# Adaptive-layernorm block: gated symmetric-score attention, then a gated ReLU feed-forward layer

A Trainium2 kernel in Tile, and a series of changes to it. Each change is traced through the code, then its result is given.

The kernel handles 8 batches of 1024 rows as 16 groups of 512 query rows. A prologue loads the weights, computes modulation rows and columns from `wm` tiles, splits the matmul operands into high and low float32r parts, and carries group (0, 0) through attention. The loop over `q` then runs the feed-forward matmuls of one group beside the softmax and attention of the next and the scores of the one after; 26 of the 56 off-diagonal 128 by 128 score blocks of each batch are PE transposes of their mirror blocks, since the score matrix is symmetric. PE writes "acc", "tr" and "y" banks in PSUM, ScalarE does activations and high parts, VectorE does reductions and evacuations, and GpSimd does SBUF elementwise work. `manual_schedule` keeps these four engines in code order, and the remaining order comes from tracked accesses and from the slots of each tag, which a tile holds from its first write until its last access.

## The reference

~~~python
import numpy as np
import jax
import jax.numpy as jnp
def _softmax(x, axis=-1):
    return jax.nn.softmax(x, axis=axis)
def _gelu(x):
    return jax.nn.gelu(x, approximate=True)
def _silu(x):
    return jax.nn.silu(x)
def _sigmoid(x):
    return jax.nn.sigmoid(x)
def _layernorm(x, axis=-1, eps=1e-05):
    m = jnp.mean(x, axis=axis, keepdims=True)
    v = jnp.var(x, axis=axis, keepdims=True)
    return (x - m) / jnp.sqrt(v + eps)
def _scatter_add(tgt, idx, src, axis=0):
    return tgt.at[idx].add(src)
def _segment_sum(src, seg, n):
    return jax.ops.segment_sum(src, seg, n)
kernel_name = 'mk_adaln_d1_jaxref_r4_e0b12a'
def setup_inputs(seed: int=0):
    np.random.seed(seed)
    _w = jnp.asarray
    def _L0_attn_setup():
        import jax, jax.numpy as jnp
        import numpy as np
        key = jax.random.key(seed)
        k1, k2, k3 = jax.random.split(key, 3)
        N, S, D = (8, 512, 256)
        x = jax.random.normal(k1, (N, S, D), dtype=jnp.float32)
        std = np.sqrt(2.0 / D).astype(np.float32)
        w_lhs = jax.random.normal(k2, (1, 1, D), dtype=jnp.float32) * std
        w_rhs = jax.random.normal(k3, (1, 1, D), dtype=jnp.float32) * std
        return {'x': x, 'w_lhs': w_lhs, 'w_rhs': w_rhs}
    _L0_attn_in = _L0_attn_setup()
    def _L0_ffn_setup():
        import jax, jax.numpy as jnp
        import numpy as np
        HIDDEN = 256
        INTER = 1024
        key = jax.random.key(seed)
        k1, k2, k3, k4, k5 = jax.random.split(key, 5)
        hidden_states = jax.random.normal(k1, (4, 512, HIDDEN), dtype=jnp.float32)
        W1 = jax.random.normal(k2, (HIDDEN, INTER), dtype=jnp.float32) * (1.0 / np.sqrt(HIDDEN))
        b1 = jax.random.normal(k3, (INTER,), dtype=jnp.float32) * 0.02
        W2 = jax.random.normal(k4, (INTER, HIDDEN), dtype=jnp.float32) * (1.0 / np.sqrt(INTER))
        b2 = jax.random.normal(k5, (HIDDEN,), dtype=jnp.float32) * 0.02
        return {'hidden_states': hidden_states, 'W1': W1, 'b1': b1, 'W2': W2, 'b2': b2}
    _L0_ffn_in = _L0_ffn_setup()
    _L0_c = _w((lambda *s: np.random.randn(*s).astype(np.float32) * 0.05)(8, 256))
    _L0_wmod = _w((lambda *s: np.random.randn(*s).astype(np.float32) * 0.05)(256, 6 * 256) * 256 ** (-0.5))
    _d = {'L0_attn_x': _L0_attn_in['x'], 'L0_attn_w_lhs': _L0_attn_in['w_lhs'], 'L0_attn_w_rhs': _L0_attn_in['w_rhs'], 'L0_ffn_W1': _L0_ffn_in['W1'], 'L0_ffn_b1': _L0_ffn_in['b1'], 'L0_ffn_W2': _L0_ffn_in['W2'], 'L0_ffn_b2': _L0_ffn_in['b2'], 'L0_c': _L0_c, 'L0_wmod': _L0_wmod}
    _x0 = _d['L0_attn_x']
    _d['L0_attn_x'] = jax.random.normal(jax.random.fold_in(jax.random.key(seed), 1), (8, 1024, 256), dtype=_x0.dtype)
    del _x0
    return _d
def reference(L0_attn_x, L0_attn_w_lhs, L0_attn_w_rhs, L0_ffn_W1, L0_ffn_b1, L0_ffn_W2, L0_ffn_b2, L0_c, L0_wmod):
    def _L0_attn_ref(x, w_lhs, w_rhs):
        import jax, jax.numpy as jnp
        import numpy as np
        lhs = x * w_lhs
        rhs = x * w_rhs
        scores = jnp.einsum('nsd,ntd->nst', lhs, rhs)
        attn = jax.nn.softmax(scores, axis=2)
        return jnp.einsum('nst,ntd->nsd', attn, x)
    def _L0_ffn_ref(hidden_states, W1, b1, W2, b2):
        import jax, jax.numpy as jnp
        import numpy as np
        HIDDEN = 256
        INTER = 1024
        h = jax.nn.relu(jnp.einsum('bsh,hi->bsi', hidden_states, W1) + b1)
        return jnp.einsum('bsi,ih->bsh', h, W2) + b2
    x = L0_attn_x
    mod = (_silu(L0_c) @ L0_wmod).reshape(L0_c.shape[0], 6, 1, -1)
    sa, ca, ga, sb, cb, gb = (mod[:, 0], mod[:, 1], mod[:, 2], mod[:, 3], mod[:, 4], mod[:, 5])
    ga = (2 * (ga >= 0) - 1) * jnp.maximum(jnp.abs(ga), 0.25)
    gb = (2 * (gb >= 0) - 1) * jnp.maximum(jnp.abs(gb), 0.25)
    h = _layernorm(x, axis=-1) * (1 + ca) + sa
    x = x + ga * _L0_attn_ref(h, L0_attn_w_lhs, L0_attn_w_rhs)
    h = _layernorm(x, axis=-1) * (1 + cb) + sb
    x = x + gb * _L0_ffn_ref(h, L0_ffn_W1, L0_ffn_b1, L0_ffn_W2, L0_ffn_b2)
    return x
_drawn_inputs = setup_inputs
def setup_inputs(seed=0):
    import zlib
    import numpy as np
    out = dict(_drawn_inputs(seed))
    spreads = {}
    factors = {'L0_attn_w_lhs': 8.0, 'L0_attn_w_rhs': 8.0, 'L0_ffn_b1': 8.0, 'L0_ffn_b2': 8.0}
    for name, (base, spread) in spreads.items():
        noise = np.random.default_rng([zlib.crc32(name.encode()), seed]).standard_normal(out[name].shape)
        drawn = base * np.exp(spread * noise) if base else spread * noise
        out[name] = jnp.asarray(drawn.astype(out[name].dtype))
    for name, factor in factors.items():
        out[name] = (out[name] * factor).astype(out[name].dtype)
    return out
~~~

## The kernel

This version passes the check below.

~~~python
from contextlib import ExitStack
import concourse.bass as bass
import concourse.tile as tile
from concourse import bass_isa, mybir
from concourse.bass import ds, ts
from concourse.masks import make_identity
from concourse._compat import with_exitstack
F32 = mybir.dt.float32
F32R = mybir.dt.float32r
AF = mybir.ActivationFunctionType
ALU = mybir.AluOpType
AX = mybir.AxisListType
PSUM = bass.MemoryType.PSUM
P = 128
EPS = 1e-5
GATE_MIN = 0.25
@with_exitstack
def adaln_block_kernel(
    ctx: ExitStack,
    tc: tile.TileContext,
    x: bass.AP,
    w_lhs: bass.AP,
    w_rhs: bass.AP,
    W1: bass.AP,
    b1: bass.AP,
    W2: bass.AP,
    b2: bass.AP,
    c: bass.AP,
    wmod: bass.AP,
    out: bass.AP,
):
    nc = tc.nc
    B, S, D = x.shape
    INTER = W1.shape[1]
    ND = D // P
    NI = INTER // P
    H = 512
    NH = S // H
    TH = H // P
    NT = S // P
    G = B * NH
    HW = D + 2
    const = ctx.enter_context(tc.tile_pool(name="const", bufs=1))
    sb = ctx.enter_context(tc.tile_pool(name="sb", bufs=2))
    ps = ctx.enter_context(tc.tile_pool(name="ps", bufs=2, space=PSUM))
    dram = ctx.enter_context(tc.tile_pool(name="dram", bufs=1, space=bass.MemoryType.DRAM))
    def bank(tag, name, bufs):
        return ps.tile([P, H], F32, tag=tag, name=name, bufs=bufs)
    def acc_bank(name):
        return bank("acc", name, 4)
    def tr_bank(name):
        return bank("tr", name, 2)
    def s_tile(name):
        return sb.tile([P, H], F32, tag="s", name=name, bufs=12)
    def row_tile(name):
        return sb.tile([P, D], F32, tag="row", name=name, bufs=4)
    c_sb = row_tile("c_sb")[:B]
    nc.sync.dma_start(out=c_sb, in_=c)
    NV = NI + 2 * ND
    vecs = const.tile([NV, P], F32, name="vecs")
    nc.scalar.dma_start(out=vecs[0:NI, :], in_=b1.rearrange("(k p) -> k p", p=P))
    nc.scalar.dma_start(
        out=vecs[NI : NI + ND, :], in_=w_lhs.rearrange("a b (k p) -> (a b k) p", p=P)
    )
    nc.scalar.dma_start(
        out=vecs[NI + ND : NV, :], in_=w_rhs.rearrange("a b (k p) -> (a b k) p", p=P)
    )
    wm = {}
    def load_wm(n, eng):
        for k in range(ND):
            wm[k, n] = s_tile(f"wm_{k}_{n}")
            eng.dma_start(out=wm[k, n], in_=wmod[ts(k, P), ts(n, H)])
    load_wm(0, nc.sync)
    xl_t = {}
    def load_x(b, g):
        t = sb.tile([P, TH, D], F32, tag="xl", name=f"xl_{b}_{g}", bufs=4)
        nc.sync.dma_start(
            out=t, in_=x[b, ds(g * H, H), :].rearrange("(t p) d -> p t d", p=P)
        )
        xl_t[b, g] = t
    load_x(0, 0)
    load_x(0, 1)
    w1_t, w2_t = {}, {}
    def load_w1():
        for k in range(ND):
            for j in range(INTER // H):
                t = sb.tile([P, H], F32, tag=f"f{'hl'[j]}", name=f"w1s_{k}_{j}", bufs=3)
                nc.sync.dma_start(out=t, in_=W1[ts(k, P), ts(j, H)])
                w1_t[k, j] = t
    def load_w2():
        for j in range(2):
            t = sb.tile([P, NI // 2, D], F32, tag="xl", name=f"w2s_{j}", bufs=4)
            nc.sync.dma_start(
                out=t,
                in_=W2[ds(j * INTER // 2, INTER // 2), :].rearrange("(i p) d -> p i d", p=P),
            )
            w2_t[j] = t
    load_w1()
    load_wm(1, nc.sync)
    load_wm(2, nc.sync)
    b2_sb = row_tile("b2_sb")[:B]
    nc.sync.dma_start(out=b2_sb, in_=b2.partition_broadcast(B))
    load_w2()
    ident = const.tile([P, P], F32, name="ident")
    make_identity(nc, ident)
    neghalf = const.tile([P, TH], F32, name="neghalf")
    nc.gpsimd.memset(neghalf, -0.5)
    pt = tr_bank("pt_c")
    for k in range(ND):
        nc.tensor.transpose(pt[:, ts(k, B)], c_sb[:, ts(k, P)], ident[:B, :B])
    nc.tensor.transpose(pt[:, ds(ND * B, NV)], vecs, ident[:NV, :NV])
    scT = const.tile([P, ND, B], F32, name="scT")
    cT, sT = pt[:, : ND * B], scT.rearrange("p k b -> p (k b)")
    nc.scalar.activation(sT, cT, AF.Exp, scale=-1.0)
    nc.vector.tensor_scalar(sT, sT, 1.0, None, ALU.add)
    nc.vector.reciprocal(sT, sT)
    nc.vector.tensor_tensor(sT, cT, sT, ALU.mult)
    cols = const.tile([P, NV], F32, name="cols")
    nc.vector.tensor_copy(cols, pt[:, ds(ND * B, NV)])
    b1_col = lambda i: cols[:, i : i + 1]
    wl_col = lambda k: cols[:, NI + k : NI + k + 1]
    wr_col = lambda k: cols[:, NI + ND + k : NI + ND + k + 1]
    colmod = const.tile([P, 2 * 2 * ND, B], F32, name="colmod")
    def mod_cols(which):
        pc = tr_bank(f"pmc_{which}")
        for j in range(2):
            for k2 in range(ND):
                at = (3 * which + j) * D + k2 * P
                for k in range(ND):
                    nc.tensor.matmul(
                        pc[:, ts(j * ND + k2, B)],
                        lhsT=wm[k, at // H][:, ds(at % H, P)],
                        rhs=scT[:, k, :],
                        start=(k == 0),
                        stop=(k == ND - 1),
                    )
        v = lambda j: colmod[:, ds((2 * which + j) * ND, ND), :].rearrange("p k b -> p (k b)")
        nc.vector.tensor_copy(v(0), pc[:, : ND * B])
        nc.vector.tensor_scalar(v(1), pc[:, ds(ND * B, ND * B)], 1.0, None, ALU.add)
    def shift_col(which, k, b):
        return colmod[:, 2 * which * ND + k, b : b + 1]
    def scale_col(which, k, b):
        return colmod[:, (2 * which + 1) * ND + k, b : b + 1]
    rows_d = dram.tile([4, B, D], F32, name="rows_d")
    mod_t = {}
    def mod_rows(s0, n):
        pm = acc_bank(f"pm_{s0}")[:B, : n * D]
        at = s0 * D
        for k in range(ND):
            nc.tensor.matmul(
                pm, lhsT=scT[:, k, :], rhs=wm[k, at // H][:, ds(at % H, n * D)],
                start=(k == 0), stop=(k == ND - 1),
            )
        for j in range(n):
            m = sb.tile([P, D], F32, tag="x2", name=f"mod_{s0 + j}", bufs=9)[:B]
            nc.scalar.copy(m, pm[:, ts(j, D)])
            mod_t[s0 + j] = m
    def gate(s):
        v = mod_t[s]
        sign = row_tile(f"sign_{s}")[:B]
        nc.vector.tensor_scalar(sign, v, 0.0, 2.0, ALU.is_ge, ALU.mult)
        nc.vector.tensor_scalar(sign, sign, -1.0, None, ALU.add)
        nc.vector.scalar_tensor_tensor(v, v, -1.0, v, ALU.mult, ALU.max)
        nc.vector.scalar_tensor_tensor(v, v, GATE_MIN, sign, ALU.max, ALU.mult)
    def store_rows():
        sa, ca, ga, gb = (mod_t[s] for s in (0, 1, 2, 5))
        nc.gpsimd.tensor_scalar(ca, ca, 1.0, None, ALU.add)
        nc.gpsimd.tensor_tensor(ca, ca, ga, ALU.mult)
        nc.sync.dma_start(out=rows_d[0], in_=ca)
        nc.gpsimd.tensor_tensor(sa, sa, ga, ALU.mult)
        nc.sync.dma_start(out=rows_d[1], in_=sa)
        nc.sync.dma_start(out=rows_d[2], in_=gb)
        nc.gpsimd.tensor_tensor(b2_sb, b2_sb, gb, ALU.mult)
        nc.sync.dma_start(out=rows_d[3], in_=b2_sb)
    rows_t = {}
    GATE_A, SHIFT_A, GATE_B, BIAS_B = range(4)
    def load_rows(b):
        for s in range(4):
            t = sb.tile([P, D], F32, tag=f"r{s}", name=f"r{s}_{b}", bufs=2)
            nc.sync.dma_start(out=t, in_=rows_d[s, b : b + 1].partition_broadcast(P))
            rows_t[b, s] = t
    w1h = const.tile([P, ND, INTER], F32R, name="w1h")
    w1l = const.tile([P, ND, INTER], F32R, name="w1l")
    w2h = const.tile([P, NI, D], F32R, name="w2h")
    w2l = const.tile([P, NI, D], F32R, name="w2l")
    def split(hi, lo, src, eng=nc.vector):
        nc.scalar.copy(hi, src)
        eng.tensor_tensor(lo, src, hi.bitcast(F32), ALU.subtract)
    def split_w1():
        for j in range(INTER // H):
            for k in range(ND):
                split(w1h[:, k, ts(j, H)], w1l[:, k, ts(j, H)], w1_t[k, j], nc.gpsimd)
    def split_w2():
        flat = lambda v: v.rearrange("p i d -> p (i d)")
        for j in range(NI // 2):
            sl = lambda w: flat(w[:, ts(j, 2), :])
            src = flat(w2_t[j // 2][:, ts(j % 2, 2), :])
            split(sl(w2h), sl(w2l), src, nc.gpsimd)
    def norm_stats(mv, src, name):
        st = sb.tile([P, nc.vector.BN_STATS_DIM], F32, tag="st", name=f"st_{name}", bufs=4)
        nc.vector.bn_stats(st, src)
        nc.vector.bn_aggr(mv, st)
    def rstd_of(r, var, n):
        nc.vector.tensor_scalar(r, var, EPS, None, ALU.add)
        nc.gpsimd.tensor_tensor(r, r, neghalf[:, :n], ALU.pow)
    hh = [const.tile([P, HW], F32R, name=f"hh_{t}") for t in range(NT)]
    hl = [const.tile([P, D], F32R, name=f"hl_{t}") for t in range(NT)]
    for t in range(NT):
        nc.gpsimd.memset(hh[t][:, D:HW].bitcast(F32), 1.0)
    T_t, st_t = {}, {}
    def ln1_stats(b, g, tiles=range(TH)):
        if (b, g) not in st_t:
            mv = sb.tile([P, TH, 2], F32, tag="mva", name=f"mva_{b}_{g}")
            r = sb.tile([P, TH], F32, tag="ra", name=f"ra_{b}_{g}")
            st_t[b, g] = (mv, r)
        for t in tiles:
            norm_stats(st_t[b, g][0][:, t, :], xl_t[b, g][:, t, :], f"a{b}_{g}_{t}")
    def ln1_rstd(b, g):
        mv, r = st_t[b, g]
        rstd_of(r, mv[:, :, 1], TH)
    def ln1_apply(b, g, t):
        mv, r = st_t[b, g]
        v = xl_t[b, g][:, t, :]
        nc.vector.tensor_scalar(
            v, v, mv[:, t, 0:1], r[:, t : t + 1], ALU.subtract, ALU.mult
        )
    def transpose_h(b, g, k):
        h = xl_t[b, g]
        if k == 0:
            for n in ("lh", "ll", "rh", "rl"):
                T_t[n, b, g] = sb.tile(
                    [P, ND, H], F32R, tag=f"{n}{g}", name=f"{n}_{b}_{g}", bufs=1
                )
        pt = tr_bank(f"pth_{b}_{g}_{k}")
        for t in range(TH):
            nc.tensor.transpose(pt[:, ts(t, P)], h[:, t, ts(k, P)], ident)
        nc.scalar.activation(
            pt, pt, AF.Identity, bias=shift_col(0, k, b), scale=scale_col(0, k, b)
        )
        for n, w in (("l", wl_col(k)), ("r", wr_col(k))):
            nc.scalar.activation(T_t[n + "h", b, g][:, k, :], pt, AF.Copy, scale=w)
        T_t[b, g, k] = pt
    def transpose_h_low(b, g, k):
        pt = T_t[b, g, k]
        for n, w in (("l", wl_col(k)), ("r", wr_col(k))):
            hi, lo = T_t[n + "h", b, g][:, k, :], T_t[n + "l", b, g][:, k, :]
            nc.vector.scalar_tensor_tensor(
                lo, pt, w, hi.bitcast(F32), ALU.mult, ALU.subtract
            )
    def split_h(b, t):
        src = xl_t[b, t // TH][:, t % TH, :]
        split(hh[t][:, :D], hl[t], src, nc.gpsimd)
    S_t, M_t = {}, {}
    LOWEST = -3.4028234663852886e38
    zeros = const.tile([P, H], F32, name="zeros")
    nc.gpsimd.memset(zeros, 0.0)
    def put(b, g, j, c0, src, part):
        n = src.shape[1]
        if (b, g, j) not in S_t:
            S_t[b, g, j] = s_tile(f"s_{b}_{g}_{j}")
        if b not in M_t:
            M_t[b] = sb.tile([P, NT, 3], F32, tag="m", name=f"m_{b}", bufs=2)
            nc.gpsimd.memset(M_t[b], LOWEST)
        nc.vector.tensor_tensor_reduce(
            S_t[b, g, j][:, ds(c0, n)], src, zeros[:, :n], 1.0, LOWEST,
            ALU.add, ALU.max, M_t[b][:, j, part : part + 1],
        )
    def score_rows(b, gt, i, gs, c0):
        pa = acc_bank(f"ps_{b}_{gt}_{i}_{gs}")
        o = pa[:, c0:H]
        n = 0
        for k in range(ND):
            for wn, mn in (("rh", "lh"), ("rh", "ll"), ("rl", "lh")):
                nc.tensor.matmul(
                    o,
                    lhsT=T_t[wn, b, gt][:, k, ts(i, P)],
                    rhs=T_t[mn, b, gs][:, k, c0:H],
                    start=(n == 0),
                    stop=(n == 3 * ND - 1),
                )
                n += 1
        return o
    def mirror(bank_of, name, src, c0, n, dst, part):
        pt = bank_of(f"{name}_{c0}")
        for q in range(n):
            nc.tensor.transpose(pt[:, ts(q, P)], S_t[src[q]][:, ts(c0, P)], ident)
        put(*dst, 0, pt[:, : n * P], part)
    def scores(b, g):
        base = g * TH
        def direct(gt, i, c0):
            put(b, g, gt * TH + i, c0, score_rows(b, gt, i, g, c0), 0 if gt == g else 2)
        D_ = [lambda i=i: direct(g, i, min(i, TH - 2) * P) for i in range(TH)]
        diag = [(b, g, base + q) for q in range(TH)]
        M_ = [
            lambda i=i: mirror(
                tr_bank, f"pts_{b}_{g}", diag, i, min(i, TH - 2), (b, g, base + i), 1
            )
            for i in range(1, TH)
        ]
        if g == 1:
            return D_, M_, [], []
        E_ = [lambda i=i: direct(1, i, 0) for i in range(TH)]
        below = [(b, 0, TH + q) for q in range(TH)]
        Z_ = [
            lambda i=i: mirror(acc_bank, f"ptq_{b}", below, i, TH, (b, 1, i), 2)
            for i in range(TH)
        ]
        return D_, M_, E_, Z_
    def column_max(b, g):
        mc = sb.tile([P, TH], F32, tag="mc", name=f"mc_{b}_{g}", bufs=2)
        nc.vector.tensor_reduce(mc, M_t[b][:, ts(g, TH), :], AX.X, ALU.max)
        M_t[b, g, "c"] = mc
    def spread_max(b, g):
        mc = M_t[b, g, "c"]
        pt = tr_bank(f"ptm_{b}_{g}")
        for i in range(TH):
            nc.tensor.transpose(
                pt[:, ts(i, P)], mc[:, i : i + 1].broadcast_to([P, P]), ident
            )
        mb = sb.tile([P, H], F32, tag="mb", name=f"mb_{b}_{g}", bufs=1)
        nc.scalar.copy(mb, pt)
        M_t[b, g, "all"] = mb
    P_t = {}
    def shift(b, g, j, eng=nc.gpsimd):
        s = S_t[b, g, j]
        eng.tensor_tensor(s, s, M_t[b, g, "all"], ALU.subtract)
    def expo(b, g, j):
        e = acc_bank(f"e_{b}_{g}_{j}")
        nc.scalar.activation(e, S_t[b, g, j], AF.Exp)
        ph = sb.tile([P, H], F32R, tag="ph", name=f"ph_{b}_{g}_{j}", bufs=NT)
        pl = sb.tile([P, H], F32R, tag="pl", name=f"pl_{b}_{g}_{j}", bufs=NT)
        split(ph, pl, e)
        P_t[b, g, j] = (ph, pl)
    x2_t, xr_t, h2_t = {}, {}, {}
    def load_xr(b, g, i):
        t = sb.tile([P, D], F32, tag="xr", name=f"xr_{b}_{g}_{i}", bufs=4)
        nc.sync.dma_start(out=t, in_=x[b, ds((g * TH + i) * P, P), :])
        xr_t[b, g, i] = t
    def shift_x(b, g, i):
        t = xr_t[b, g, i]
        nc.gpsimd.tensor_tensor(t, t, rows_t[b, SHIFT_A], ALU.add)
    def attend_part(b, g, i, j):
        ph, pl = P_t[b, g, j]
        for n, (w, m, wd) in enumerate(((ph, hh, HW), (ph, hl, D), (pl, hh, HW))):
            nc.tensor.matmul(
                x2_t[b, g, i, "o"][:, :wd],
                lhsT=w[:, ts(i, P)],
                rhs=m[j][:, :wd],
                start=(j == 0 and n == 0),
                stop=(j == NT - 1 and n == 2),
            )
    def attend(b, g, i):
        x2_t[b, g, i, "o"] = acc_bank(f"po_{b}_{g}_{i}")
        for j in range(NT):
            attend_part(b, g, i, j)
    def residual(b, g, i):
        po = x2_t[b, g, i, "o"]
        x2 = sb.tile([P, D], F32, tag="x2", name=f"x2_{b}_{g}_{i}", bufs=9)
        mv = sb.tile([P, 2], F32, tag="mvb", name=f"mvb_{b}_{g}_{i}", bufs=4)
        r = sb.tile([P, 1], F32, tag="rb", name=f"rb_{b}_{g}_{i}", bufs=4)
        x2_t[b, g, i] = x2
        st_t[b, g, i] = (mv, r)
        rl = sb.tile([P, 1], F32, tag="rl", name=f"rl_{b}_{g}_{i}", bufs=4)
        nc.vector.reciprocal(rl, po[:, D : D + 1])
        nc.vector.scalar_tensor_tensor(
            x2, po[:, :D], rl, rows_t[b, GATE_A], ALU.mult, ALU.mult
        )
        nc.vector.tensor_tensor(x2, x2, xr_t[b, g, i], ALU.add)
        norm_stats(mv, x2, f"b{b}_{g}_{i}")
        rstd_of(r, mv[:, 1:2], 1)
    def ln2_apply(b, g, i):
        mv, r = st_t[b, g, i]
        xn = row_tile(f"xn_{b}_{g}_{i}")
        st_t[b, g, i, "x"] = xn
        nc.vector.tensor_scalar(
            xn, x2_t[b, g, i], mv[:, 0:1], r, ALU.subtract, ALU.mult
        )
    def ln2_transpose(b, g, i):
        if i == 0:
            h2_t[b, g] = tuple(
                sb.tile([P, ND, H], F32R, tag=f"h2{n}", name=f"h2{n}_{b}_{g}", bufs=1)
                for n in "hl"
            )
        xn = st_t[b, g, i, "x"]
        pt = tr_bank(f"ptx_{b}_{g}_{i}")[:, :D]
        for k in range(ND):
            nc.tensor.transpose(pt[:, ts(k, P)], xn[:, ts(k, P)], ident)
        for k in range(ND):
            v = pt[:, ts(k, P)]
            nc.scalar.activation(
                v, v, AF.Identity, bias=shift_col(1, k, b), scale=scale_col(1, k, b)
            )
        hi, lo = (h2[:, :, ts(i, P)] for h2 in h2_t[b, g])
        src = pt.rearrange("p (k s) -> p k s", k=ND)
        nc.scalar.copy(hi, src)
        h2_t[b, g, i] = lambda: nc.vector.tensor_tensor(lo, src, hi.bitcast(F32), ALU.subtract)
    def bias_x2(b, g, i):
        x2 = x2_t[b, g, i]
        nc.gpsimd.tensor_tensor(x2, x2, rows_t[b, BIAS_B], ALU.add)
    f_t, y_t = {}, {}
    def up(b, g, i):
        hi, lo = h2_t[b, g]
        pf = acc_bank(f"pf_{b}_{g}_{i}")
        n = 0
        for k in range(ND):
            for w, m in ((w1h, hi), (w1h, lo), (w1l, hi)):
                nc.tensor.matmul(
                    pf, lhsT=w[:, k, ts(i, P)], rhs=m[:, k, :],
                    start=(n == 0), stop=(n == 3 * ND - 1),
                )
                n += 1
        fh = sb.tile([P, H], F32R, tag="fh", name=f"fh_{b}_{g}_{i}", bufs=3)
        fl = sb.tile([P, H], F32R, tag="fl", name=f"fl_{b}_{g}_{i}", bufs=3)
        f_t[b, g, i] = (fh, fl)
        return pf
    def activate(b, g, i, pf, on_dve=False):
        fh, fl = f_t[b, g, i]
        if on_dve:
            nc.vector.tensor_scalar(pf, pf, b1_col(i), 0.0, ALU.add, ALU.max)
        else:
            nc.scalar.activation(pf, pf, AF.Relu, bias=b1_col(i))
        split(fh, fl, pf)
    def down(b, g, i, tiles=range(TH)):
        if (b, g) not in y_t:
            y_t[b, g] = [bank("y", f"py_{b}_{g}_{t}", 2) for t in range(TH // 2)]
        fh, fl = f_t[b, g, i]
        for t in tiles:
            for n, (w, m) in enumerate(((fh, w2h), (fh, w2l), (fl, w2h))):
                nc.tensor.matmul(
                    y_t[b, g][t // 2][:, ts(t % 2, D)],
                    lhsT=w[:, ts(t, P)],
                    rhs=m[:, i, :],
                    start=(i == 0 and n == 0 and t % 2 == 0),
                    stop=(i == NI - 1 and n == 2),
                    skip_group_check=True,
                )
    fin_t = {}
    def finish_gate(b, g, t):
        y = row_tile(f"y_{b}_{g}_{t}")
        fin_t[b, g, t] = y
        nc.vector.tensor_tensor(
            y, y_t[b, g][t // 2][:, ts(t % 2, D)], rows_t[b, GATE_B], ALU.mult
        )
    def finish_add(b, g, t, eng=nc.gpsimd):
        x2 = x2_t[b, g, t]
        eng.tensor_tensor(x2, x2, fin_t[b, g, t], ALU.add)
        nc.sync.dma_start(out=out[b, ds((g * TH + t) * P, P), :], in_=x2)
    LAG = 2
    KEEP = 2
    SUBS = {0: (0, 1), 1: (2,), 2: (3, 4), 3: (5,), 4: (6, 7)}
    DVE_RELU = ()
    EXPS = {1: (0,), 2: (1,), 3: (2,), 4: (3, 4), 5: (5,), 6: (6,), 7: (7,)}
    def run(*steps):
        for f in steps:
            f()
    def score_phase(two, ln, kept, extra):
        T_ = lambda i: ln2_transpose(*ln, i)
        L_ = lambda i: h2_t[(*ln, i)]()
        K_ = [lambda i=i, t=t: down(*kept, i, (t,)) for i in range(NI - KEEP, NI) for t in range(TH)]
        if not kept:
            K_ = [lambda: None] * (KEEP * TH)
        if not two:
            ln2_apply(*ln, TH - 1)
            run(*K_[:2])
            T_(TH - 2)
            L_(TH - 2)
            run(*K_[2:])
            T_(TH - 1)
            L_(TH - 1)
            return
        D_, M_, E_, Z_ = scores(*two)
        X_ = extra + [lambda: None] * (12 - len(extra))
        D_[0]()
        ln2_apply(*ln, TH - 1)
        D_[1]()
        T_(TH - 2)
        D_[2]()
        L_(TH - 2)
        D_[3]()
        if E_:
            E_[0]()
            run(*X_[:2])
            for i in range(3):
                run(M_[i], E_[i + 1], *X_[2 + 2 * i : 4 + 2 * i])
            T_(TH - 1)
            L_(TH - 1)
            for i in range(TH):
                run(Z_[i])
            column_max(*two)
            run(*X_[8:])
            run(*K_[:5])
            spread_max(*two)
            run(*K_[5:])
        else:
            run(K_[0], K_[1], M_[0], K_[2], M_[1], K_[3], M_[2])
            column_max(*two)
            T_(TH - 1)
            L_(TH - 1)
            run(*K_[4:7])
            spread_max(*two)
            run(*X_)
            run(*K_[7:])
    ln1_stats(0, 0)
    ln1_rstd(0, 0)
    mod_cols(0)
    split_w1()
    for t in range(TH):
        ln1_apply(0, 0, t)
    ln1_stats(0, 1)
    ln1_rstd(0, 1)
    for k in range(ND):
        transpose_h(0, 0, k)
        transpose_h_low(0, 0, k)
    mod_rows(0, 2)
    mod_rows(2, 1)
    mod_rows(5, 1)
    mod_cols(1)
    split_w2()
    D_, M_, E_, Z_ = scores(0, 0)
    for t in range(TH):
        ln1_apply(0, 1, t)
    run(*D_)
    for k in range(ND):
        transpose_h(0, 1, k)
        transpose_h_low(0, 1, k)
    for t in range(NT):
        split_h(0, t)
    load_x(1, 0)
    load_x(1, 1)
    for i in range(TH):
        load_xr(0, 0, i)
    run(E_[0], M_[0], E_[1])
    gate(2)
    run(M_[1], E_[2])
    gate(5)
    run(M_[2], E_[3])
    store_rows()
    load_rows(0)
    run(*Z_)
    column_max(0, 0)
    spread_max(0, 0)
    for i in range(TH):
        x2_t[0, 0, i, "o"] = acc_bank(f"po_0_0_{i}") if i < 2 else bank("y", f"po_0_0_{i}", 2)
    for j in range(NT):
        shift(0, 0, j, nc.vector if j in (0, 2, 4) else nc.gpsimd)
        expo(0, 0, j)
        ln1_stats(1, j // TH, (j % TH,))
        for i in range(TH - 1):
            attend_part(0, 0, i, j)
    for g in range(NH):
        ln1_rstd(1, g)
    for j in range(NT):
        attend_part(0, 0, TH - 1, j)
    for i in range(TH):
        shift_x(0, 0, i)
    for i in range(TH):
        residual(0, 0, i)
        if i:
            ln2_apply(0, 0, i - 1)
        if i >= 2:
            ln2_transpose(0, 0, i - 2)
            h2_t[0, 0, i - 2]()
    score_phase((0, 1), (0, 0), None, [])
    for g in range(NH):
        for t in range(TH):
            ln1_apply(1, g, t)
    prev = None
    for q in range(G):
        cur = divmod(q, NH)
        nxt = divmod(q + 1, NH) if q + 1 < G else None
        two = divmod(q + 2, NH) if q + 2 < G else None
        nb = cur[0] + 1
        first = cur[1] == 0 and nb < B
        second = cur[1] == NH - 1 and nb < B
        if second:
            load_rows(nb)
        if first and nb + 1 < B:
            load_x(nb + 1, 0)
            load_x(nb + 1, 1)
        if nxt:
            for i in range(TH):
                load_xr(*nxt, i)
        for i in range(NI):
            pf = up(*cur, i)
            if nxt:
                for j in SUBS.get(i, ()):
                    shift(*nxt, j)
                if i == 5:
                    for t in range(TH):
                        shift_x(*nxt, t)
            if prev and i < 2:
                for t in range(2 * i, 2 * i + 2):
                    finish_gate(*prev, t)
            activate(*cur, i, pf, first and i in DVE_RELU)
            if nxt:
                for j in EXPS.get(i, ()):
                    expo(*nxt, j)
            if q == 0 and i == 3:
                transpose_h(1, 0, 0)
                transpose_h_low(1, 0, 0)
            if first and i == (5 if q == 0 else 2):
                transpose_h(nb, 0, 1)
                transpose_h_low(nb, 0, 1)
            if second and nb + 1 < B:
                ln1_stats(nb + 1, i // TH, (i % TH,))
                if i % TH == TH - 1:
                    ln1_rstd(nb + 1, i // TH)
            if prev and i == 6:
                for t in range(TH):
                    finish_add(*prev, t)
            if LAG <= i < NI + LAG - KEEP:
                down(*cur, i - LAG)
        for i in range(NI - LAG, NI - KEEP):
            down(*cur, i)
        if nxt:
            for i in range(TH):
                attend(*nxt, i)
                if second and nb + 1 < B and i == 0:
                    for g in range(NH):
                        for t in range(TH):
                            ln1_apply(nb + 1, g, t)
                if first and i < ND:
                    transpose_h(nb, 1, i)
                if i >= 2:
                    ln2_transpose(*nxt, i - 2)
                residual(*nxt, i)
                if i:
                    ln2_apply(*nxt, i - 1)
                if first and i < ND:
                    transpose_h_low(nb, 1, i)
                if i >= 2:
                    h2_t[(*nxt, i - 2)]()
                bias_x2(*cur, i)
            extra = []
            if first:
                extra = [lambda t=t: split_h(nb, t) for t in range(NT)]
            if second and nb + 1 < B:
                extra = [
                    lambda: transpose_h(nb + 1, 0, 0),
                    lambda: transpose_h_low(nb + 1, 0, 0),
                ]
            score_phase(two, nxt, cur, extra)
        else:
            for i in range(NI - KEEP, NI):
                down(*cur, i)
        prev = cur
    for t in range(TH):
        bias_x2(*prev, t)
    for t in range(TH):
        finish_gate(*prev, t)
        finish_add(*prev, t, nc.vector)
_INS = [
    "L0_attn_x",
    "L0_attn_w_lhs",
    "L0_attn_w_rhs",
    "L0_ffn_W1",
    "L0_ffn_b1",
    "L0_ffn_W2",
    "L0_ffn_b2",
    "L0_c",
    "L0_wmod",
]
def kernel(**inputs):
    import numpy as _np
    import concourse.bacc as _bacc
    import concourse.tile as _tile
    from concourse import mybir as _mybir
    from concourse.bass_utils import run_bass_kernel_spmd as _run
    nc = _bacc.Bacc("TRN2", target_bir_lowering=False, num_devices=1)
    arrays, args = {}, []
    for name in _INS:
        a = _np.ascontiguousarray(inputs[name])
        arrays[f"in_{name}_dram"] = a
        args.append(
            nc.dram_tensor(
                f"in_{name}_dram", a.shape, _mybir.dt.from_np(a.dtype), kind="ExternalInput"
            ).ap()
        )
    shape = tuple(inputs["L0_attn_x"].shape)
    args.append(nc.dram_tensor("out_0_dram", shape, F32, kind="ExternalOutput").ap())
    E = _mybir.EngineType
    with _tile.TileContext(nc) as tc:
        with tc.manual_schedule(engines={E.PE, E.Activation, E.DVE, E.Pool}):
            adaln_block_kernel(tc, *args)
    r = _run(nc, [arrays], core_ids=[0])
    return r.results[0]["out_0_dram"]
~~~

## The check

Each version is built for the chip and then run in the instruction-level simulator with its race detector on. The run must end, and the outputs must be finite and agree with the reference within bounds. A version can fail by a data race (a PSUM bank conflict among them), a semaphore race, a deadlock, NaN or inf, wrong values, a read of memory that it has not written, or a refusal by the build. The simulator fills memory that was never written with NaN and refuses most reads of bytes that still belong to an earlier tile. Tile gives a tile its slot at its first write; tiles of one tag take their slots in the order in which the code first writes them, while other ready work may be reordered; a deadlock over slots is found when the kernel is built.

## Change 1, to the kernel above

~~~diff
--- before.py
+++ after.py
@@ -503,32 +503,32 @@
     ln1_stats(0, 0)
     ln1_rstd(0, 0)
     mod_cols(0)
-    split_w1()
     for t in range(TH):
         ln1_apply(0, 0, t)
     ln1_stats(0, 1)
     ln1_rstd(0, 1)
+    split_w1()
     for k in range(ND):
         transpose_h(0, 0, k)
         transpose_h_low(0, 0, k)
-    mod_rows(0, 2)
-    mod_rows(2, 1)
-    mod_rows(5, 1)
-    mod_cols(1)
+        for t in range(2 * k, 2 * k + 2):
+            ln1_apply(0, 1, t)
     split_w2()
     D_, M_, E_, Z_ = scores(0, 0)
-    for t in range(TH):
-        ln1_apply(0, 1, t)
-    run(*D_)
+    run(*D_[:2])
     for k in range(ND):
         transpose_h(0, 1, k)
         transpose_h_low(0, 1, k)
+        D_[2 + k]()
     for t in range(NT):
         split_h(0, t)
     load_x(1, 0)
     load_x(1, 1)
     for i in range(TH):
         load_xr(0, 0, i)
+    mod_rows(0, 2)
+    mod_rows(2, 1)
+    mod_rows(5, 1)
     run(E_[0], M_[0], E_[1])
     gate(2)
     run(M_[1], E_[2])
@@ -539,10 +539,14 @@
     run(*Z_)
     column_max(0, 0)
     spread_max(0, 0)
+    mod_cols(1)
     for i in range(TH):
         x2_t[0, 0, i, "o"] = acc_bank(f"po_0_0_{i}") if i < 2 else bank("y", f"po_0_0_{i}", 2)
     for j in range(NT):
         shift(0, 0, j, nc.vector if j in (0, 2, 4) else nc.gpsimd)
+    for i in range(TH):
+        shift_x(0, 0, i)
+    for j in range(NT):
         expo(0, 0, j)
         ln1_stats(1, j // TH, (j % TH,))
         for i in range(TH - 1):
@@ -551,8 +555,6 @@
         ln1_rstd(1, g)
     for j in range(NT):
         attend_part(0, 0, TH - 1, j)
-    for i in range(TH):
-        shift_x(0, 0, i)
     for i in range(TH):
         residual(0, 0, i)
         if i:
~~~

The change reorders the prologue: split_w1, ln1_apply(0, 1, t) and D_[2], D_[3] are repositioned, the mod_rows calls follow load_xr, mod_cols(1) follows spread_max(0, 0), and shift_x(0, 0, i) precedes expo. Two things are to be checked: whether the "s" slots of wm[k, 1] and wm[k, 2] are released before Z_ first writes its S_t tiles, and whether rows_t[0, SHIFT_A] is loaded without waiting on later Pool work.

`mod_cols(1)` takes `at` as 768, 896, 1024 and 1152, so its matmuls read `wm[k, 1]` and `wm[k, 2]`, and they are the last readers of those four "s" tiles. `mod_rows(0, 2)`, before `E_[0]`, is the last reader of the two `wm[k, 0]` tiles. Six wm tiles and `s_0_0_0` to `s_0_0_5` make 12; `s_0_0_6` and `s_0_0_7` take the two freed slots. When `Z_[0]` first writes `s_0_1_0`, eight score tiles and four wm tiles hold all 12.

The score tiles end at `expo(0, 0, j)`, behind `shift`, which reads the output of `spread_max(0, 0)`. The wm tiles end at `mod_cols(1)`, whose "tr" bank `pmc_1` is first written after `ptm_0_0`. The transposes into `ptm_0_0` read the result of `column_max(0, 0)`, and that reduces `M_t[0][:, 0, 2]`, written by the very `tensor_tensor_reduce` of `Z_[0]` that lacks a slot. The circle closes.

`store_rows()` and `load_rows(0)` precede `Z_`, and the `sa` product precedes `shift_x` on GpSimd, so the row load holds; it cannot free an "s" slot.

Verdict: it deadlocks.

Result: the version deadlocked.

~~~text
DeadlockException: Deadlock detected!
Tile xr_0_1_0_819 (needed by I-820, InstDMACopy from kernel.py::337) is waiting for a slot of tag 'xr' of pool 'sb' (bufs=4); all of that tag's slots are held by xr_0_0_0_327, xr_0_0_1_329, xr_0_0_2_331, xr_0_0_3_333.
Tile xl_3_0_2043 (needed by I-2044, InstDMACopy from kernel.py::77) is waiting for a slot of tag 'xl' of pool 'sb' (bufs=4); all of that tag's slots are held by xl_1_0_323, xl_1_1_325, xl_2_0_815, xl_2_1_817.
Tile s_0_1_0_430 (needed by I-431, InstCustomDveAnt from kernel.py::264) is waiting for a slot of tag 's' of pool 'sb' (bufs=12); all of that tag's slots are held by s_0_0_0_252, s_0_0_1_263, s_0_0_2_286, s_0_0_3_305, s_0_0_4_359, s_0_0_5_371, s_0_0_6_389, s_0_0_7_407, wm_0_1_90, wm_0_2_94, wm_1_1_92, wm_1_2_96.
[cut]
~~~

## Change 2, to the kernel above

~~~diff
--- before.py
+++ after.py
@@ -503,32 +503,33 @@
     ln1_stats(0, 0)
     ln1_rstd(0, 0)
     mod_cols(0)
-    split_w1()
     for t in range(TH):
         ln1_apply(0, 0, t)
     ln1_stats(0, 1)
     ln1_rstd(0, 1)
+    split_w1()
     for k in range(ND):
         transpose_h(0, 0, k)
         transpose_h_low(0, 0, k)
-    mod_rows(0, 2)
-    mod_rows(2, 1)
-    mod_rows(5, 1)
-    mod_cols(1)
+        for t in range(2 * k, 2 * k + 2):
+            ln1_apply(0, 1, t)
     split_w2()
     D_, M_, E_, Z_ = scores(0, 0)
-    for t in range(TH):
-        ln1_apply(0, 1, t)
-    run(*D_)
+    run(*D_[:2])
     for k in range(ND):
         transpose_h(0, 1, k)
         transpose_h_low(0, 1, k)
+        D_[2 + k]()
     for t in range(NT):
         split_h(0, t)
     load_x(1, 0)
     load_x(1, 1)
     for i in range(TH):
         load_xr(0, 0, i)
+    mod_rows(0, 2)
+    mod_rows(2, 1)
+    mod_rows(5, 1)
+    mod_cols(1)
     run(E_[0], M_[0], E_[1])
     gate(2)
     run(M_[1], E_[2])
@@ -543,6 +544,9 @@
         x2_t[0, 0, i, "o"] = acc_bank(f"po_0_0_{i}") if i < 2 else bank("y", f"po_0_0_{i}", 2)
     for j in range(NT):
         shift(0, 0, j, nc.vector if j in (0, 2, 4) else nc.gpsimd)
+    for i in range(TH):
+        shift_x(0, 0, i)
+    for j in range(NT):
         expo(0, 0, j)
         ln1_stats(1, j // TH, (j % TH,))
         for i in range(TH - 1):
@@ -551,8 +555,6 @@
         ln1_rstd(1, g)
     for j in range(NT):
         attend_part(0, 0, TH - 1, j)
-    for i in range(TH):
-        shift_x(0, 0, i)
     for i in range(TH):
         residual(0, 0, i)
         if i:
~~~

The change reorders the prologue: split_w1, ln1_apply(0, 1, t) and D_[2], D_[3] are repositioned, mod_rows and mod_cols(1) move to just before E_[0], and shift_x(0, 0, i) precedes expo. Two things are to be checked: whether every wm tile has its last read before E_[2], E_[3] and Z_ need its "s" slot, and whether each ln1_apply(0, 1, t) precedes the transpose_h and split_h that read it.

`mod_cols(0)` and `mod_rows(0, 2)` read `wm[k, 0]`; `mod_rows(2, 1)`, `mod_rows(5, 1)` and `mod_cols(1)` read `wm[k, 1]` and `wm[k, 2]`. Before the `mod_rows` calls and `mod_cols(1)`, `D_[0]` to `D_[3]` first write `s_0_0_0` to `s_0_0_3`, so 6 + 4 = 10 of 12 "s" slots are used. The matmuls of `mod_rows` and `mod_cols(1)` need only `scT`, wm and banks: the `D_` "acc" banks are emptied by `put`, the "tr" banks by `transpose_h_low`, both earlier in the code. Every wm read therefore precedes `E_[0]`, and the later need is `s_0_0_0` to `s_0_0_7` plus `s_0_1_0` to `s_0_1_3`, exactly 12.

In the `k` loop `range(2 * k, 2 * k + 2)` gives t = 0, 1 and then 2, 3, after `ln1_rstd(0, 1)`. `transpose_h(0, 1, k)` reads all four tiles of `xl_t[0, 1]` only in the next loop, and `split_h(0, t)` follows that. `D_[2]` and `D_[3]` read `T_t` of group 0 alone. `shift_x(0, 0, i)` stands after `load_rows(0)` and before `residual`, so each reader finds its data.

Verdict: it passes the check.

Result: the version passed the check.

## Change 3, to the kernel above

~~~diff
--- before.py
+++ after.py
@@ -260,7 +260,7 @@
             S_t[b, g, j] = s_tile(f"s_{b}_{g}_{j}")
         if b not in M_t:
             M_t[b] = sb.tile([P, NT, 3], F32, tag="m", name=f"m_{b}", bufs=2)
-            nc.gpsimd.memset(M_t[b], LOWEST)
+            nc.vector.memset(M_t[b], LOWEST)
         nc.vector.tensor_tensor_reduce(
             S_t[b, g, j][:, ds(c0, n)], src, zeros[:, :n], 1.0, LOWEST,
             ALU.add, ALU.max, M_t[b][:, j, part : part + 1],
~~~

The change issues the memset that fills M_t[b] with LOWEST from the Vector engine instead of GpSimd. Two things are to be checked: whether the memset is ordered before every tensor_tensor_reduce that writes a part of M_t[b], and whether the slot of tag "m" is free when the memset's turn comes in the Vector engine's program order.

`put` creates `M_t[b]` on its first call for a batch and fills it on the line before that call's `nc.vector.tensor_tensor_reduce`; the `if b not in M_t` test keeps later calls from refilling it. Memset and reduces now all stand on the Vector engine, the memset first. Each reduce writes `M_t[b][:, j, part : part + 1]`, bytes the memset wrote, so the tracked overlap orders each behind it. `column_max` also reads part 1 of rows 0 and 4, which no mirror writes because `M_` starts at i = 1; the memset gives these `LOWEST`.

Tag "m" has 2 slots. `M_t[0]` and `M_t[1]` take them, and `M_t[2]` is first written at q = 2, where `two` is (2, 0). The last reader of `M_t[0]` is `column_max(0, 1)`, in the `score_phase` call before the `q` loop. In general `M_t[b]` starts at q = 2b - 2 and `column_max(b - 2, 1)` ran at q = 2b - 5. That freeing reduce is earlier on the same engine, so the memset waits for nothing queued behind it.

Verdict: it passes the check.

Result: the version passed the check.
